# A change to a kernel

A Trainium2 kernel in raw Bass. Each change is traced through the code before it is run; then its result is given, and at the end why.

## The inputs

The reference program's inputs, by name, type and shape:

~~~text
x: float32 [4, 512, 256]
ctx_512: float32 [4, 1601, 128]
L0_attn_Wq: float32 [256, 1024]
L0_attn_Wk: float32 [256, 256]
L0_attn_Wv: float32 [256, 256]
L0_attn_Wconv: float32 [1536, 4]
L0_attn_Wa: float32 [256, 16]
L0_attn_Walpha: float32 [256, 16]
L0_attn_Wb: float32 [256, 4]
L0_attn_A_log: float32 [16]
L0_attn_dt_bias: float32 [16]
L0_attn_norm_w: float32 [64]
L0_attn_Wo: float32 [1024, 256]
L0_xattn_Wq: float32 [256, 256]
L0_xattn_bq: float32 [256]
L0_xattn_Wk: float32 [128, 256]
L0_xattn_bk: float32 [256]
L0_xattn_Wv: float32 [128, 256]
L0_xattn_bv: float32 [256]
L0_ffn_Wr: float32 [8, 256]
L0_ffn_br: float32 [8]
L0_ffn_W1: float32 [8, 1024, 256]
L0_ffn_b1: float32 [8, 1024]
L0_ffn_W2: float32 [8, 256, 1024]
L0_ffn_b2: float32 [8, 256]
L0_ffn_gamma: float32 [256]
L0_ffn_beta: float32 [256]
L1_attn_Wqkv: float32 [768, 256]
L1_attn_bqkv: float32 [768]
L1_attn_Wproj: float32 [256, 256]
L1_attn_bproj: float32 [256]
L1_attn_qn_w: float32 [16]
L1_attn_kn_w: float32 [16]
L1_xattn_Wk: float32 [256, 256]
L1_xattn_bk: float32 [256]
L1_xattn_Wq: float32 [256, 256]
L1_xattn_bq: float32 [256]
L1_xattn_Wv: float32 [256, 256]
L1_xattn_bv: float32 [256]
L1_xattn_Wck: float32 [128, 256]
L1_xattn_bck: float32 [256]
L1_xattn_Wcq: float32 [256, 256]
L1_xattn_bcq: float32 [256]
L1_xattn_Wcv: float32 [128, 256]
L1_xattn_bcv: float32 [256]
L1_xattn_Wp: float32 [256, 256]
L1_xattn_bp: float32 [256]
L1_ffn_W_in: float32 [256, 1024]
L1_ffn_b_in: float32 [1024]
L1_ffn_W_out: float32 [1024, 256]
L1_ffn_b_out: float32 [256]
~~~

## The kernel

This version passes the check below. Parts that the changes do not touch are left out, as marked.

~~~python
from contextlib import ExitStack
import numpy as np
import concourse.bass as bass
from concourse import mybir
F32 = mybir.dt.float32
BF16 = mybir.dt.bfloat16
ALU = mybir.AluOpType
ACT = mybir.ActivationFunctionType
AX = mybir.AxisListType.X
RMAX = bass.bass_isa.ReduceOp.max
P = 128
B, T, D = 4, 512, 256
TT = T // P
NT = B * TT
KD = D // P
# ... lines 16 to 19 left out
PRIMED = 1
HQ, HKV, HK, KW = 16, 4, 64, 4
# ... lines 22 to 31 left out
E, F = 8, 1024
FT = F // P
class Chain:
    def __init__(self, eng, sem, per):
        self.eng, self.sem, self.per, self.n, self.k = eng, sem, per, 0, 0
    def begin(self, n):
        self.n, self.k = n, 0
    def done(self, ins):
        ins.then_inc(self.sem, 1)
        self.k += 1
    def wait(self):
        self.eng.wait_ge(self.sem, self.n * self.per + self.k)
    def link(self, ins):
        self.done(ins)
        self.wait()
    def end(self):
        assert self.k == self.per, (self.sem, self.k)
class Core:
    pass
def bc(ap, shape):
    return ap.to_broadcast(shape)
def tools(nc, ctx, stage):
    def sb(name, shape, dt=F32):
        return ctx.enter_context(nc.sbuf_tensor(f"{stage}_{name}", shape, dt))
    def ps(name, shape, dt=F32):
        return ctx.enter_context(nc.psum_tensor(f"{stage}_{name}", shape, dt))
    def sem(name):
        return nc.alloc_semaphore(f"{stage}_{name}")
    return sb, ps, sem
def constants(nc, k, x_in, ctx):
    sb, ps, sem = tools(nc, ctx, "c")
    k.x = sb("x", [P, NT, D])
    k.ident = sb("ident", [P, P])
# ... lines 65 to 68 left out
    k.ln_eps = sb("ln_eps", [P, 1])
# ... lines 70 to 73 left out
    with nc.Block() as block:
# ... lines 75 to 79 left out
        def _(pool):
            for tile, value in ((k.ident, 0.0), (k.identb, 0.0), (k.mask_kq, 0.0), (k.mask_qk, 0.0), (k.tri, 1.0),
                                (k.ln_eps, LN_EPS), (k.eps, EPS), (k.tiny, 1e-18), (k.one, 1.0)):
                pool.memset(tile[:], value).then_inc(filled, 1)
            pool.wait_ge(filled, 9)
            for tile in (k.ident, k.identb):
# ... lines 86 to 93 left out
class Norm:
    def __init__(self, nc, k, sb, sem):
        self.nc, self.k = nc, k
        self.st = sb("ln_st", [P, TT, 6])
        self.mv = sb("ln_mv", [P, TT, 2])
        self.spare = sb("ln_spare", [P, 1])
        self.lnv = sb("ln_lnv", [P, TT])
        self.rstd = sb("ln_rstd", [P, TT])
        self.xn = sb("ln_xn", [P, TT, D])
        self.xT = sb("ln_xT", [P, KD, T])
        self.s_bn, self.s_mv, self.s_ln, self.s_rstd = (sem(f"ln_{x}") for x in ("bn", "mv", "log", "rstd"))
        self.s_xn, self.s_turned, self.s_xT = (sem(f"ln_{x}") for x in ("xn", "turned", "xT"))
    def stats(self, dve, b, n):
        for t in range(TT):
            dve.bn_stats(self.st[:, t, :], self.k.x[:, b * TT + t, :]).then_inc(self.s_bn, 1)
        dve.wait_ge(self.s_bn, n * TT + TT)
        dve.memset(self.spare[:], 0.0)
        for t in range(TT):
            dve.bn_aggr(self.mv[:, t, :], self.st[:, t, :]).then_inc(self.s_mv, 1)
    def rstd_of(self, act, n):
        act.wait_ge(self.s_mv, n * TT + TT)
        act.activation(self.lnv[:], self.mv[:, :, 1], ACT.Ln, bias=self.k.ln_eps[:]).then_inc(self.s_ln, 1)
        act.wait_ge(self.s_ln, n + 1)
        act.activation(self.rstd[:], self.lnv[:], ACT.Exp, scale=-0.5).then_inc(self.s_rstd, 1)
    def scale(self, dve, b, n):
        dve.wait_ge(self.s_rstd, n + 1)
        for t in range(TT):
            dve.tensor_scalar(self.xn[:, t, :], self.k.x[:, b * TT + t, :], self.mv[:, t, 0:1],
                              self.rstd[:, t:t + 1], ALU.subtract, ALU.mult).then_inc(self.s_xn, 1)
    def turn(self, pe, n, two_banks):
        pe.wait_ge(self.s_xn, n * TT + TT)
        for h in range(KD):
            for t in range(TT):
                pe.transpose(two_banks[:, h, t * P:(t + 1) * P], self.xn[:, t, h * P:(h + 1) * P],
                             self.k.ident[:]).then_inc(self.s_turned, 1)
# ... lines 129 to 134 stand in the diff
        sb, ps, sem = tools(nc, ctx, "ga")
        ln = Norm(nc, k, sb, sem)
        w = sb("w", [P, KD, CW + SMALL])
        taps = sb("taps", [P, 4, KW])
        rows = sb("rows", [P, 2 * G4])
        wo = sb("wo", [P, 2, D])
        wos = sb("wos", [P, 2, D])
        normw = sb("normw", [P, 1])
        cv = sb("cv", [P, 4, T])
# ... lines 144 to 156 left out
        kT = sb("kT", [P, T])
        vT = sb("vT", [HK, T])
# ... lines 159 to 169 left out
        on = sb("on", [P, TT, G4, HK])
        sso, lno, ro = (sb(x, [P, TT * G4]) for x in ("sso", "lno", "ro"))
        oT = sb("oT", [P, 2, TT, P])
        bank = ps("bank", [P, 8, 512])
        s_w, s_t, s_r, s_wo, s_nw = (sem(x) for x in ("w", "taps", "rows", "wo", "normw"))
        s_proj, s_small, s_conv, s_smallc, s_az, s_es, s_l1 = (
            sem(x) for x in ("proj", "small", "conv", "smallc", "az", "es", "l1"))
        s_g, s_G, s_Gc, s_E, s_Ee, s_D, s_De = (sem(x) for x in ("g", "G", "Gc", "E", "Ee", "D", "De"))
        s_silu, s_kvt, s_ssk, s_nk, s_kn, s_v, s_kT, s_kTc = (
            sem(x) for x in ("silu", "kvt", "ssk", "nk", "kn", "v", "kT", "kTc"))
        s_KVw, s_st, s_H, s_W, s_Wm, s_Y, s_X, s_Xs = (
            sem(x) for x in ("KVw", "st", "H", "W", "Wm", "Y", "X", "Xs"))
        s_O, s_o, s_sq, s_ss, s_ro, s_on, s_oT, s_oTc, s_out, s_x = (
            sem(x) for x in ("O", "o", "sq", "ss", "ro", "on", "oT", "oTc", "out", "x"))
        s_Hb, s_zero, s_lag = sem("Hb"), sem("zero"), sem("lag")
        s_gd, s_wos, c_dve, c_act = sem("gd"), sem("wos"), sem("c_dve"), sem("c_act")
        turned = bank[:, 6:8, :]
# ... lines 187 to 189 left out
        st = bank[:, 6:8, :].rearrange("p a (c i f) -> p (a c) i f", c=2, i=2)
# ... lines 191 to 195 left out
        with nc.Block() as block:
            @block.sync
            def _(sp):
                sp.dma_start(normw[:], d["ga_normw"]).then_inc(s_nw, 16)
                with sp.Fori(0, B) as b:
                    with sp.Fori(0, HKV) as j:
# ... lines 202 to 209 left out
                        sp.dma_start(wo[:], d["ga_wo"][j].rearrange("(h p) n -> p h n", p=P)).then_inc(s_wo, 16)
            @block.tensor
            def _(pe):
                pe.sem_inc(s_small, PRIMED)
                def project(n):
                    pe.wait_ge(s_w, n * 16 + 16)
                    for m in (2, 3, 0, 1):
                        M = P if m < 3 else HK
# ... lines 218 to 221 left out
                def attend(n):
# ... lines 223 to 269 left out
                    for r in range(3):
                        X = X0 if r == 0 else X1
# ... lines 272 to 336 left out
            def _(dve):
# ... lines 338 to 345 left out
                def convolve(n, lag):
# ... lines 347 to 350 left out
                    for at, m in enumerate((2, 3, 0, 1)):
                        M = P if m < 3 else HK
                        if lag == 0:
                            dve.wait_ge(s_proj, n * 4 + at + 1)
                            ins = dve.tensor_scalar(cv[0:M, m, :], bank[0:M, m, :], taps[0:M, m, KW - 1:KW], None,
                                                    ALU.mult)
                        else:
                            ins = dve.scalar_tensor_tensor(
# ... lines 359 to 364 left out
                def attend(n):
# ... lines 366 to 399 left out
                    for c in range(TT - 1):
                        if c % 2 == 0:
                            dve.wait_ge(s_De, n * 2 + c // 2 + 1)
                        for q in range(2):
                            ins = dve.tensor_tensor(
# ... lines 405 to 413 left out
                    for c in range(1, TT - 1):
                        for i in range(2):
                            ins = dve.scalar_tensor_tensor(Hs[:, c, i, :], Hs[:, c - 1, i, :],
# ... lines 417 to 478 left out
            def _(act):
# ... lines 480 to 490 left out
                def attend(n):
# ... lines 492 to 499 left out
                    for c in range(TT):
                        ins = act.activation(sq[:, c * HK:(c + 1) * HK], kps[:, c, 0:HK], ACT.Square,
# ... lines 502 to 509 left out
                    for cc in range(2):
                        act.wait_ge(s_D, n * 2 + cc + 1)
                        for q in range(2):
                            for c in range(2):
                                for i in range(2):
                                    h = 2 * i + q
                                    ins = act.activation(Dm[:, cc, q, c, i, :], pair(cc)[:, q, c, i, :], ACT.Exp,
                                                         bias=negG[:, 2 * cc + c, h:h + 1])
                        ins.then_inc(s_De, 1)
                    act.wait_ge(s_kT, n * 4 + 4)
                    for q in range(2):
                        part = slice(q * HK, (q + 1) * HK)
                        ins = act.activation(kTn[part, q], kps[part], ACT.Copy)
                    ins.then_inc(s_kTc, 1)
                    for c in range(TT - 1):
                        act.wait_ge(s_H, n * 3 + c + 1)
                        for q in range(2):
                            part = slice(q * HK, (q + 1) * HK)
                            ins = act.activation(Hb[part, c, :, :, q, :],
# ... lines 529 to 547 left out
def context_attention(nc, k, d):
    ctx = ExitStack()
    with ctx:
        sb, ps, sem = tools(nc, ctx, "ca")
        ln = Norm(nc, k, sb, sem)
# ... lines 553 to 564 left out
        bank = ps("bank", [P, 8, 512])
        s_w, s_c = sem("w"), sem("c")
        s_kp, s_k, s_qp, s_q, s_vp, s_v = (sem(x) for x in ("kp", "k", "qp", "q", "vp", "v"))
        s_S, s_m, s_e, s_tp, s_t, s_o, s_r, s_x = (sem(x) for x in ("S", "m", "e", "tp", "t", "o", "r", "x"))
# ... lines 569 to 572 left out
        with nc.Block() as block:
# ... lines 574 to 585 left out
            def _(pe):
                pe.sem_inc(s_vp, PRIMED)
                pe.wait_ge(s_w, 6 * 16)
                with pe.Fori(0, B) as b:
# ... lines 590 to 626 left out
                    for t in range(TT):
# ... lines 628 to 641 left out
                        for g, (at, count) in enumerate(groups):
                            pe.wait_ge(s_t, (b * TT + t) * 4 + g + 1)
                            if g == 0 and t:
                                pe.wait_ge(s_x, b * TT + t + PRIMED)
# ... lines 646 to 649 left out
                        mm.then_inc(s_o, 1)
            @block.vector
            def _(dve):
                dve.sem_inc(s_x, PRIMED)
                dve.wait_ge(s_w, 6 * 16)
                with dve.Fori(0, B) as b:
# ... lines 656 to 658 left out
                    for g in range(VG):
                        dve.wait_ge(s_vp, b * VG + g + 1 + PRIMED)
                        if g < VG - 1:
                            dve.tensor_tensor(V[:, 2 * g:2 * g + 2, :],
                                              bank[:, vbank[g % 4], :].rearrange("p (a n) -> p a n", a=2),
                                              bc(bv[:].unsqueeze(1), [P, 2, D]), ALU.add).then_inc(s_v, 1)
                        else:
                            dve.tensor_tensor(V[0:CLAST, 2 * g, :], bank[0:CLAST, vbank[g % 4], 0:D], bv[0:CLAST],
                                              ALU.add).then_inc(s_v, 1)
                    def top(t):
                        dve.wait_ge(s_S, b * TT + t + 1)
                        dve.reduce_max(nm[:, t:t + 1], bank[:, 0:4, :].rearrange("p a n -> p (a n)")[:, 0:LC],
                                       axis=AX, negate=True).then_inc(s_m, 1)
                    top(0)
                    for t in range(TT):
# ... lines 674 to 685 left out
                        dve.wait_ge(s_o, b * TT + t + 1)
                        dve.scalar_tensor_tensor(k.x[:, b * TT + t, :], bank[:, 6, 0:D], rinv[:, t:t + 1],
                                                 k.x[:, b * TT + t, :], ALU.mult, ALU.add).then_inc(s_x, 1)
                    dve.wait_ge(s_x, b * TT + TT + PRIMED)
            @block.scalar
            def _(act):
                act.preload_act_table_set(EXP_LN)
                act.wait_ge(s_w, 6 * 16)
                with act.Fori(0, B) as b:
                    for h in range(KD):
                        act.wait_ge(s_kp, b * 2 + h + 1)
                        act.activation(kT[:, h, :], bank[:, 0:4, :].rearrange("p a n -> p (a n)")[:, 0:LC],
                                       ACT.Identity, bias=bk[:, h:h + 1]).then_inc(s_k, 1)
                    ln.rstd_of(act, b)
                    for h in range(KD):
                        act.wait_ge(s_qp, b * 2 + h + 1)
                        act.activation(qT[:, h, :], bank[:, 4 + h, :], ACT.Identity,
                                       bias=bq[:, h:h + 1]).then_inc(s_q, 1)
                    def exps(t):
# ... lines 705 to 707 left out
                        act.activation(Pr[:], bank[:, 0:4, :].rearrange("p a n -> p (a n)")[:, 0:LC], ACT.Exp,
                                       bias=nm[:, t:t + 1], accum_out=rsum[:, t:t + 1]).then_inc(s_e, 1)
                    exps(0)
                    for t in range(TT):
                        for g in (1, 3):
                            at, count = groups[g]
                            kn = P if g == 1 else CLAST
                            act.wait_ge(s_tp, (b * TT + t) * 4 + g + 1)
                            act.wait_ge(s_t, (b * TT + t) * 4 + g)
                            act.activation(PT[0:kn, at:at + count, :],
                                           bank[0:kn, 5, 0:count * P].rearrange("p (a n) -> p a n", n=P),
                                           ACT.Copy).then_inc(s_t, 1)
                        if t + 1 < TT:
                            exps(t + 1)
def experts(nc, k, d):
# ... lines 723 to 729 stand in the diff
        br = sb("br", [P, E])
        b2 = sb("b2", [E, D])
        b1 = [sb(f"b1_{i}", [P, FT]) for i in range(2)]
        gamma, beta = sb("gamma", [P, D]), sb("beta", [P, D])
        iota = sb("iota", [P, E])
        iotaw = sb("iotaw", [P, E], mybir.dt.int32)
        lg = sb("lg", [P, NT, E])
        top = sb("top", [P, NT, E])
        idx = sb("idx", [P, NT, E], mybir.dt.uint32)
        idf = sb("idf", [P, NT, 2])
        dif, ex, de, w1s, w2s = (sb(x, [P, NT]) for x in ("dif", "exp", "den", "w1s", "w2s"))
        oh = sb("oh", [P, 2, NT, E])
        rw = sb("rw", [P, NT, E])
        rT = sb("rT", [E, NT, P])
        W1 = [sb(f"W1_{i}", [P, KD, F]) for i in range(2)]
        W2 = [sb(f"W2_{i}", [P, FT, D]) for i in range(2)]
        hT = [sb(f"hT_{i}", [P, FT, T]) for i in range(2)]
        gst, gmv = sb("gst", [P, NT, 6]), sb("gmv", [P, NT, 2])
# ... lines 748 to 757 stand in the diff
        c_dve = sem("c_dve")
        with nc.Block() as block:
            @block.sync
            def _(sp):
                for tile, name in ((br, "ex_br"), (b2, "ex_b2"), (gamma, "ex_gamma"),
                                   (beta, "ex_beta"), (wr, "ex_wr")):
                    sp.dma_start(tile[:], d[name]).then_inc(s_w, 16)
                def load(e, par):
# ... lines 766 to 770 left out
                with sp.Fori(0, E // 2 - 1) as e2:
                    for par in range(2):
                        sp.wait_ge(s_o, e2 * (2 * B * TT) + (par + 1) * B * TT)
                        load(e2 * 2 + 2 + par, par)
            @block.gpsimd
            def _(pool):
                pool.iota(iotaw[:], pattern=[[1, E]], base=0, channel_multiplier=0).then_inc(s_io, 1)
                pool.wait_ge(s_io, 1)
                pool.tensor_copy(iota[:], iotaw[:]).then_inc(s_io, 1)
# ... lines 780 to 797 stand in the diff
                pe.wait_ge(s_rT, 1)
                for t in range(NT):
                    mm = pe.matmul(bank[:, t // 2, (t % 2) * D:(t % 2 + 1) * D], rT[:, t, :], b2[:],
                                   start=True, stop=True)
                mm.then_inc(s_b2, 1)
                pe.wait_ge(s_acc0, 1)
                with pe.Fori(0, E // 2) as e2:
                    for par in range(2):
                        pe.wait_ge(s_w1[par], e2 * 32 + 32)
                        pe.wait_ge(s_w2[par], e2 * 16 + 16)
                        for b in range(B):
                                u = b % 2
                                n = e2 * (2 * B) + par * B + b
                                for f in range(FT):
                                    if f < 4:
                                        pe.wait_ge(s_hr, n * FT + PRIMED)
                                    else:
                                        pe.wait_ge(s_hr, n * FT + f - 3 + PRIMED)
                                    for h in range(KD):
                                        mm = pe.matmul(bank[:, f % 4, :], W1[par][:, h, f * P:(f + 1) * P],
                                                       xT[:, h, b * T:(b + 1) * T], start=h == 0, stop=h == KD - 1)
                                    mm.then_inc(s_h, 1)
                                pe.wait_ge(s_acc, n * TT + PRIMED)
                                for t in range(TT):
                                    for f in range(FT):
                                        if t == 0:
                                            pe.wait_ge(s_hr, n * FT + f + 1 + PRIMED)
                                        mm = pe.matmul(bank[:, 4 + t, 0:D], hT[u][:, f, t * P:(t + 1) * P],
                                                       W2[par][:, f, :], start=f == 0, stop=f == FT - 1)
# ... lines 827 to 851 stand in the diff
                for t in range(NT):
                    ins = dve.max_index(idx[:, t, :], top[:, t, :], lg[:, t, :])
                own.link(ins)
                own.link(dve.tensor_copy(idf[:], idx[:, :, 0:2]))
                dve.tensor_tensor(dif[:], top[:, :, 1], top[:, :, 0], ALU.subtract).then_inc(s_dif, 1)
                dve.wait_ge(s_ex, 1)
                own.link(dve.tensor_scalar(de[:], ex[:], 1.0, None, ALU.add))
                own.link(dve.reciprocal(w1s[:], de[:]))
                own.link(dve.tensor_tensor(w2s[:], w1s[:], ex[:], ALU.mult))
                dve.wait_ge(s_io, 2)
                for a in range(2):
                    own.link(dve.tensor_tensor(oh[:, a], bc(iota[:].unsqueeze(1), [P, NT, E]),
                                               bc(idf[:, :, a:a + 1], [P, NT, E]), ALU.is_equal))
                for a, ws in enumerate((w1s, w2s)):
                    own.link(dve.tensor_tensor(oh[:, a], oh[:, a], bc(ws[:].unsqueeze(2), [P, NT, E]), ALU.mult))
                dve.tensor_tensor(rw[:], oh[:, 0], oh[:, 1], ALU.add).then_inc(s_rw, 1)
                dve.wait_ge(s_rtp, 1)
                dve.tensor_copy(rT[:], bank[0:E, 0:4, :].rearrange("p a (t q) -> p (a t) q", q=P)).then_inc(s_rT, 1)
                dve.wait_ge(s_b2, 1)
                dve.tensor_tensor(acc[:].rearrange("p t n -> p (t n)"), bank[:].rearrange("p a n -> p (a n)"),
                                  acc[:].rearrange("p t n -> p (t n)"), ALU.add).then_inc(s_acc0, 1)
                dve.wait_ge(s_acc0, 1)
                with dve.Fori(0, E // 2) as e2:
                    for par in range(2):
                        for b in range(B):
                                n = e2 * (2 * B) + par * B + b
                                dve.wait_ge(s_acc, n * TT + PRIMED)
                                for t in range(TT):
                                    dve.wait_ge(s_o, n * TT + t + 1)
                                    tile = b * TT + t
                                    dve.scalar_tensor_tensor(
                                        acc[:, tile, :], bank[:, 4 + t, 0:D],
                                        rw[:, tile, bass.ds(e2 * 2 + par, 1)],
                                        acc[:, tile, :], ALU.mult, ALU.add).then_inc(s_acc, 1)
                dve.wait_ge(s_acc, 2 * B * TT * (E // 2) + PRIMED)
                for t in range(NT):
                    ins = dve.bn_stats(gst[:, t, :], acc[:, t, :])
                own.link(ins)
# ... lines 890 to 910 stand in the diff
                    for par in range(2):
                        for b in range(B):
                                u = b % 2
                                n = e2 * (2 * B) + par * B + b
                                for f in range(FT):
                                    act.wait_ge(s_h, n * FT + f + 1)
                                    act.activation(hT[u][:, f, :], bank[:, f % 4, :], ACT.Relu,
                                                   bias=b1[par][:, f:f + 1])\
                                       .then_inc(s_hr, 1)
                act.wait_ge(s_gmv, 1)
                act.activation(gln[:], gmv[:, :, 1], ACT.Ln, bias=k.ln_eps[:]).then_inc(s_gln, 1)
                act.wait_ge(s_gln, 1)
                act.activation(grs[:], gln[:], ACT.Exp, scale=-0.5).then_inc(s_grs, 1)
class Split:
# ... lines 925 to 943 left out
class Heads:
    ROWS, FULL = 6 * HD, 6 * HD + 3
    def __init__(self, nc, sb, sem, name, keys, causal):
        self.keys, self.causal = keys, causal
        self.tiles = [(at, min(P, keys - at)) for at in range(0, keys, P)]
        self.U = 2 * len(self.tiles)
        parts = -(-keys // 512)
        cuts = [keys * c // parts for c in range(parts + 1)]
        self.chunks = [(cuts[c], cuts[c + 1] - cuts[c]) for c in range(parts)]
        self.NM = TT * 4 * parts
        self.q = [sb(f"{name}_q{u}", [P, 4, T], BF16) for u in range(2)]
        self.k = [sb(f"{name}_k{u}", [P, 4, keys], BF16) for u in range(2)]
        self.V = sb(f"{name}_V", [P, len(self.tiles), H, SH])
        self.y = sb(f"{name}_y", [P, TT, D])
        self.dq = nc.dram_tensor(f"{name}_q_parts", (B, H, 6, HD, T), BF16, kind="Internal").ap()
        self.dk = nc.dram_tensor(f"{name}_k_parts", (B, H, 3, HD, keys), BF16, kind="Internal").ap()
        self.loaded = [sem(f"{name}_loaded{u}") for u in range(2)]
        self.s_const = sem(f"{name}_const")
# ... lines 962 to 969 left out
class Call:
    def __init__(self, kind, g):
        self.kind, self.g, self.u = kind, g, g % 2
class Batch:
    def __init__(self, calls, prep):
        self.calls = [Call(*c) for c in calls]
        self.first = [("max", j) for j in range(self.calls[0].kind.NM)]
        side = len(self.first)
        self.prep_side = {}
        pairs = tiles = 0
        for i, c in enumerate(self.calls):
            c.pair0, c.tile0 = pairs, tiles
            pairs += c.kind.U
            tiles += c.kind.U // 2
            c.turn0, c.turned = side, side + 4
            side += 4
            if i:
                self.calls[i - 1].out0 = side
                side += 1
            maxima = self.calls[i + 1].kind.NM if i + 1 < len(calls) else 0
            c.preps = list(prep[i])
            c.beside0 = side
            c.beside = [("max", j) for j in range(maxima)]
            for at, u in enumerate(c.preps):
                c.beside.insert((at + 1) * maxima // (len(c.preps) + 1) + at, ("prep", u))
            for j, (what, u) in enumerate(c.beside):
                if what == "prep":
                    self.prep_side[u] = side + j
            side += len(c.beside)
        self.calls[-1].out0 = side
        self.sides = side + 1
class Attention:
# ... lines 1002 to 1004 left out
    def __init__(self, k, sb, sem, bank, calls, prep, prep_at):
        self.k, self.bank, self.prep = k, bank, prep
        self.NC = len(calls)
        self.with_prep, self.alone = Batch(calls, prep_at), Batch(calls, [()] * self.NC)
        self.calls = self.alone.calls
        self.NU = sum(c.kind.U for c in self.calls)
        self.NK = self.NU // 2
        self.part = sb("at_part", [P, TT, 4, 4])
        self.mx, self.rest = sb("at_mx", [P, TT * 4]), sb("at_rest", [P, TT * 4])
        self.m3 = sb("at_m3", [P, TT * 4, 3], BF16)
        self.pr = sb("at_pr", [P, self.PROBS, 2, T])
        self.yT = sb("at_yT", [P, T])
        self.rec = sb("at_rec", [P, TT, 4])
        (self.side_full, self.side_free, self.s_m3, self.s_link, self.scored, self.weighed, self.summed,
         self.s_yT, self.s_rec) = (sem(f"at_{x}") for x in (
             "side_full", "side_free", "m3", "link", "scored", "weighed", "summed", "yT", "rec"))
# ... lines 1021 to 1042 left out
        mm = pe.matmul(dst[:, 0:N], c.kind.q[c.u][0:Heads.ROWS, h, t * P:(t + 1) * P],
                       c.kind.k[c.u][0:Heads.ROWS, h, at:at + N], start=True, stop=True)
# ... lines 1045 to 1136 left out
    def dve_max(self, dve, s0, side, c, step):
        t, h, chunk, _, N = self.maximum_of(c, step)
        dve.wait_ge(self.side_full, s0 + (side + 1))
        dve.reduce_max(self.part[:, t, h, chunk:chunk + 1], self.bank[:, 4 + side % self.SIDES, 0:N],
                       axis=AX).then_inc(self.side_free, 1)
    def dve_turn(self, dve, b, s0, i, c):
        n = b * (self.NC * self.LINKS) + i * self.LINKS
        dve.wait_ge(self.side_free, s0 + c.turn0)
        dve.reduce_max(self.mx[:], self.part[:, :, :, 0:len(c.kind.chunks)].rearrange("p t h c -> p (t h) c"),
                       axis=AX, negate=True).then_inc(self.s_link, 1)
# ... lines 1147 to 1210 left out
    def sp_load(self, sp, b, i, ahead=False, fresh=False):
        c = self.calls[i]
        for before in self.calls:
# ... lines 1214 to 1219 left out
class Project:
    def __init__(self, nc, k, sb, sem, bank, name, yT):
        self.k, self.bank, self.yT = k, bank, yT
        self.w, self.bias = sb(f"{name}_w", [P, KD, D]), sb(f"{name}_b", [P, D])
        self.s_w, self.s_t, self.s_c, self.s_p, self.s_b, self.s_x = (
            sem(f"{name}_{x}") for x in ("w", "t", "c", "p", "b", "x"))
# ... lines 1226 to 1251 left out
class SelfPrep:
# ... lines 1253 to 1256 left out
    def __init__(self, nc, k, sb, sem, heads):
        self.k, self.heads = k, heads
        self.ln = Norm(nc, k, sb, sem)
        self.w, self.bias = sb("w", [P, KD, 3 * D]), sb("bias", [P, 3 * D])
        self.nw = sb("nw", [P, 2 * D])
        self.qk, self.sq = sb("qk", [P, TT, 2 * D]), sb("sq", [P, TT, 2 * D])
        self.ss, self.lg, self.rs = (sb(x, [P, TT, 2 * H]) for x in ("ss", "lg", "rs"))
        self.nv = sb("nv", [P, TT, D])
        self.full = sb("full", [P, 2 * KD, T])
        self.parts = sb("parts", [P, KD, 3, 2, T], BF16)
        self.s_w, self.s_ss, self.s_lg, self.s_rs, self.s_pool, self.s_values = (
            sem(x) for x in ("w", "ss", "lg", "rs", "pool", "values"))
        self.stored = [sem(f"stored{half}") for half in range(KD)]
# ... lines 1270 to 1280 left out
        ln = self.ln
# ... lines 1282 to 1373 left out
        sb, ps, sem = tools(nc, ctx, "sa")
        bank = ps("bank", [P, 8, 512])
# ... lines 1376 to 1449 left out
class CrossPrep:
# ... lines 1451 to 1455 left out
    def __init__(self, nc, k, sb, sem, own, con):
        self.k, self.own, self.con = k, own, con
        self.ln = Norm(nc, k, sb, sem)
        self.w = sb("w", [P, KD, 4 * D])
        self.wc = sb("wc", [P, 2 * D])
        self.bcol = sb("bcol", [P, KD, 4])
        self.brow = sb("brow", [P, 2, D])
        self.cT = sb("cT", [P, LC])
        self.N = 3 * T + LC
        self.full = sb("full", [P, self.N])
        self.parts = sb("parts", [P, 3, self.N], BF16)
        self.nv, self.ncv = sb("nv", [P, TT, D]), sb("ncv", [P, CT, D])
        self.s_w, self.s_c, self.s_split, self.s_values = (sem(x) for x in ("w", "c", "split", "values"))
        self.stored = [sem(f"stored{half}") for half in range(KD)]
# ... lines 1470 to 1483 left out
        ln, w, wc, cT = self.ln, self.w, self.wc, self.cT
# ... lines 1485 to 1575 left out
        last = self.TURN + self.HALF + self.OWN_V + self.CON_V - 1
# ... lines 1577 to 1583 left out
def cross_attention(nc, k, d):
    ctx = ExitStack()
    with ctx:
        sb, ps, sem = tools(nc, ctx, "xa")
        bank = ps("bank", [P, 8, 512])
        own = Heads(nc, sb, sem, "own", T, True)
# ... lines 1590 to 1598 left out
        with nc.Block() as block:
# ... lines 1600 to 1624 left out
            def _(pool):
                pool.sem_inc(prep.s_split, PRIMED)
# ... lines 1627 to 1632 left out
            def _(pe):
# ... lines 1634 to 1641 left out
                with pe.Fori(0, B - 1) as b:
                    pe.wait_ge(pr.s_x, b + PRIMED)
                    batch(b, at.with_prep)
                pe.wait_ge(pr.s_x, B - 1 + PRIMED)
                batch(B - 1, at.alone)
            @block.vector
            def _(dve):
                dve.sem_inc(pr.s_x, PRIMED)
# ... lines 1650 to 1653 left out
                def batch(b, order):
                    at.dve_batch(dve, b, at.before(b), order)
                    dve.wait_ge(at.side_free, at.before(b) + order.sides)
                    dve.tensor_tensor(own.y[:], own.y[:], con.y[:], ALU.add).then_inc(s_y, 1)
                    pr.dve(dve, b, b)
                with dve.Fori(0, B - 1) as b:
# ... lines 1660 to 1662 left out
            def _(act):
                act.sem_inc(prep.s_values, PRIMED)
# ... lines 1665 to 1668 left out
                prep.act_values(act, 0, at.side_free, at.alone_done)
                with act.Fori(0, B - 1) as b:
                    at.act_batch(act, b, at.with_prep)
                    act.wait_ge(at.summed, b * at.NK + at.NK)
                    prep.act_values(act, b + 1, at.side_free, at.done(b))
                at.act_batch(act, B - 1, at.alone)
def quantized_ffn(nc, k, d):
    ROUND = 1.5 * 2.0 ** 23
# ... lines 1677 to 1683 stand in the diff
        wo = sb("wo", [P, FT, D])
        bi = sb("bi", [P, FT])
        bo = sb("bo", [P, D])
        am, cl, rc, sc, isc = (sb(x, [P, 2, FT]) for x in ("am", "cl", "rc", "sc", "isc"))
        xm, xmf, xa = sb("xm", [P, 1]), sb("xmf", [P, 4]), sb("xa", [P, 1])
        xs, xis = sb("xs", [P, 1]), sb("xis", [P, 1])
        ha, hmf, hs, his = sb("ha", [P, 1]), sb("hmf", [P, 4]), sb("hs", [P, 1]), sb("his", [P, 1])
        hm = sb("hm", [P, B * FT])
        hm1 = sb("hm1", [P, 1])
# ... lines 1693 to 1706 stand in the diff
            @block.gpsimd
            def _(pool):
                pool.wait_ge(s_xm, 1)
                pool.partition_all_reduce(xa[:], xm[:], P, RMAX).then_inc(s_xa, 1)
                pool.wait_ge(s_hm1, 1)
                pool.partition_all_reduce(ha[:], hm1[:], P, RMAX).then_inc(s_ha, 1)
            def scales(own, dve, amax, floor_to, rec, scale, inv, top):
                own.link(dve.tensor_scalar(floor_to, amax, 1e-8, None, ALU.max))
# ... lines 1715 to 1738 stand in the diff
                            pe.wait_ge(s_g, i - 3)
                        for h in range(KD):
                            mm = pe.matmul(bank[:, 4 + i % 4, :], wiq[:, h, f * P:(f + 1) * P],
# ... lines 1742 to 1749 stand in the diff
                        mm = pe.matmul(bank[:, t % 8, 0:D], hT[:, t // TT, f, (t % TT) * P:(t % TT + 1) * P],
                                       wo[:, f, :], start=f == 0, stop=f == FT - 1)
# ... lines 1752 to 1796 stand in the diff
                                   apply_absolute_value=True).then_inc(s_hm, 1)
                dve.wait_ge(s_hm, B * FT)
                dve.reduce_max(hm1[:], hm[:], axis=AX).then_inc(s_hm1, 1)
                for t in range(TT * B // 4):
                    own.link(dve.tensor_tensor(k.x[:, 4 * t:4 * t + 4, :], k.x[:, 4 * t:4 * t + 4, :],
# ... lines 1802 to 1823 stand in the diff
                        i = b * FT + f
                        act.wait_ge(s_h, i + 1)
                        act.activation(hT[:, b, f, :], bank[:, 4 + i % 4, :], ACT.Gelu, bias=bi[:, f:f + 1],
                                       scale=isf[:, f:f + 1]).then_inc(s_g, 1)
STAGES = [gated_attention, context_attention, experts, self_attention, cross_attention, quantized_ffn]
def program(nc, d, out, stages):
    k = Core()
    ctx = ExitStack()
# ... lines 1832 to 1845 left out
def layout(i):
# ... lines 1847 to 1865 left out
    d["ca_bq"], d["ca_bk"] = (f[f"L0_xattn_b{x}"].reshape(KD, P).T for x in "qk")
    d["ca_bv"] = np.tile(f["L0_xattn_bv"], (P, 1))
    d["ex_wr"] = f["L0_ffn_Wr"].T.reshape(KD, P, E).transpose(1, 0, 2)
# ... lines 1869 to 1903 left out
~~~

## The check

Each version is built for the chip and then run in the instruction-level simulator with its race detector on. The run must end, and the outputs must be finite and agree with the reference within bounds. A version can fail by a data race, a semaphore race, a deadlock, NaN or inf, wrong values, a read of memory that it has not written, or a refusal by the build. The simulator fills memory that was never written with NaN and refuses most reads of bytes that still belong to an earlier tile.

## Change 1, to the kernel above

~~~diff
--- before.py
+++ after.py
@@ -129,6 +129,43 @@
     def keep(self, dve, n, two_banks):
         dve.wait_ge(self.s_turned, n * TT * KD + TT * KD)
         dve.tensor_copy(self.xT[:], two_banks[:]).then_inc(self.s_xT, 1)
+class WholeNorm:
+    def __init__(self, k, sb, sem, xn, xT, banks):
+        self.k, self.xn, self.xT, self.banks = k, xn, xT, banks
+        self.st, self.mv = sb("ln_st", [P, NT, 6]), sb("ln_mv", [P, NT, 2])
+        self.lnv, self.rstd_, self.spare = sb("ln_lnv", [P, NT]), sb("ln_rstd", [P, NT]), sb("ln_spare", [P, 1])
+        self.s_bn, self.s_mv, self.s_ln, self.s_rstd, self.s_xn, self.s_turned, self.s_xT = (
+            sem(f"ln_{x}") for x in ("bn", "mv", "log", "rstd", "xn", "turned", "xT"))
+    def stats(self, dve):
+        for t in range(NT):
+            dve.bn_stats(self.st[:, t, :], self.k.x[:, t, :]).then_inc(self.s_bn, 1)
+        dve.wait_ge(self.s_bn, NT)
+        for t in range(NT):
+            dve.bn_aggr(self.mv[:, t, :], self.st[:, t, :]).then_inc(self.s_mv, 1)
+    def rstd(self, act):
+        act.wait_ge(self.s_mv, NT)
+        act.activation(self.lnv[:], self.mv[:, :, 1], ACT.Ln, bias=self.k.ln_eps[:]).then_inc(self.s_ln, 1)
+        act.wait_ge(self.s_ln, 1)
+        act.activation(self.rstd_[:], self.lnv[:], ACT.Exp, scale=-0.5).then_inc(self.s_rstd, 1)
+    def scale(self, dve):
+        dve.wait_ge(self.s_rstd, 1)
+        for t in range(NT):
+            dve.tensor_scalar(self.xn[:, t, :], self.k.x[:, t, :], self.mv[:, t, 0:1], self.rstd_[:, t:t + 1],
+                              ALU.subtract, ALU.mult).then_inc(self.s_xn, 1)
+    def two_banks(self, b):
+        return self.banks[:, 2 * (b % 2):2 * (b % 2) + 2, :]
+    def turn(self, pe, b):
+        pe.wait_ge(self.s_xn, (b + 1) * TT)
+        if b >= 2:
+            pe.wait_ge(self.s_xT, b - 1)
+        for h in range(KD):
+            for t in range(TT):
+                mm = pe.transpose(self.two_banks(b)[:, h, t * P:(t + 1) * P],
+                                  self.xn[:, b * TT + t, h * P:(h + 1) * P], self.k.ident[:])
+        mm.then_inc(self.s_turned, 1)
+    def keep(self, dve, b):
+        dve.wait_ge(self.s_turned, b + 1)
+        dve.tensor_copy(self.xT[:, :, b * T:(b + 1) * T], self.two_banks(b)).then_inc(self.s_xT, 1)
 def gated_attention(nc, k, d):
     ctx = ExitStack()
     with ctx:
@@ -723,7 +760,6 @@
     ctx = ExitStack()
     with ctx:
         sb, ps, sem = tools(nc, ctx, "ex")
-        ln = Norm(nc, k, sb, sem)
         xT = sb("xT", [P, KD, NT * P])
         acc = sb("acc", [P, NT, D])
         wr = sb("wr", [P, KD, E])
@@ -748,10 +784,11 @@
         gln, grs = sb("gln", [P, NT]), sb("grs", [P, NT])
         spare = sb("spare", [P, 1])
         bank = ps("bank", [P, 8, 512])
+        ln = WholeNorm(k, sb, sem, acc, xT, bank[:, 4:8, :])
         s_w = sem("w")
         s_w1, s_w2 = ([sem(f"{x}_{i}") for i in range(2)] for x in ("w1", "w2"))
-        s_keep, s_lg, s_lgs, s_rw, s_rtp, s_rT, s_b2, s_acc0 = (
-            sem(x) for x in ("keep", "lg", "lgs", "rw", "rtp", "rT", "b2", "acc0"))
+        s_beta, s_lg, s_rw, s_rtp, s_rT, s_b2, s_acc0 = (
+            sem(x) for x in ("beta", "lg", "rw", "rtp", "rT", "b2", "acc0"))
         s_dif, s_ex, s_io = sem("dif"), sem("ex"), sem("iota")
         s_h, s_hr, s_o, s_acc = sem("h"), sem("hr"), sem("o"), sem("acc")
         s_gmv, s_gln, s_grs = sem("gmv"), sem("gln"), sem("grs")
@@ -780,18 +817,16 @@
             @block.tensor
             def _(pe):
                 pe.wait_ge(s_w, 5 * 16)
-                with pe.Fori(0, B) as b:
-                    pe.wait_ge(s_keep, b + PRIMED)
-                    ln.turn(pe, b, bank[:, 6:8, :])
-                    pe.wait_ge(ln.s_xT, b + 1)
-                    pe.wait_ge(s_lgs, b + PRIMED)
-                    for t in range(TT):
-                        for h in range(KD):
-                            mm = pe.matmul(bank[:, 5, t * E:(t + 1) * E], ln.xT[:, h, t * P:(t + 1) * P], wr[:, h, :],
-                                           start=h == 0, stop=h == KD - 1)
-                    mm.then_inc(s_lg, 1)
+                for b in range(B):
+                    ln.turn(pe, b)
+                for t in range(NT):
+                    if t % TT == 0:
+                        pe.wait_ge(ln.s_xT, t // TT + 1)
+                    for h in range(KD):
+                        mm = pe.matmul(bank[:, 0, t * E:(t + 1) * E], xT[:, h, t * P:(t + 1) * P], wr[:, h, :],
+                                       start=h == 0, stop=h == KD - 1)
+                mm.then_inc(s_lg, 1)
                 pe.wait_ge(s_rw, 1)
-                pe.wait_ge(s_keep, B + PRIMED)
                 for t in range(NT):
                     mm = pe.transpose(bank[0:E, t // 4, (t % 4) * P:(t % 4 + 1) * P], rw[:, t, :], k.ident[:])
                 mm.then_inc(s_rtp, 1)
@@ -827,25 +862,18 @@
                                     mm.then_inc(s_o, 1)
             @block.vector
             def _(dve):
-                dve.sem_inc(s_keep, PRIMED)
-                dve.sem_inc(s_lgs, PRIMED)
                 dve.sem_inc(s_acc, PRIMED)
-                own = Chain(dve, c_dve, 17)
+                own = Chain(dve, c_dve, 14)
                 dve.wait_ge(s_w, 5 * 16)
-                with dve.Fori(0, B) as b:
-                    ln.stats(dve, b, b)
-                    ln.scale(dve, b, b)
-                    ln.keep(dve, b, bank[:, 6:8, :])
-                    dve.wait_ge(ln.s_xT, b + 1)
-                    dve.tensor_copy(xT[:, :, bass.ds(b * T, T)], ln.xT[:])
-                    dve.tensor_copy(acc[:, bass.ds(b * TT, TT), :], ln.xn[:]).then_inc(s_keep, 1)
-                    dve.wait_ge(s_lg, b + 1)
-                    dve.tensor_tensor(lg[:, bass.ds(b * TT, TT), :],
-                                      bank[:, 5, 0:TT * E].rearrange("p (t e) -> p t e", e=E),
-                                      bc(br[:].unsqueeze(1), [P, TT, E]), ALU.add).then_inc(s_lgs, 1)
-                    dve.wait_ge(s_keep, b + 1 + PRIMED)
+                ln.stats(dve)
+                ln.scale(dve)
+                for b in range(B):
+                    ln.keep(dve, b)
                 own.begin(0)
-                dve.wait_ge(s_lgs, B + PRIMED)
+                dve.wait_ge(s_lg, 1)
+                own.link(dve.tensor_tensor(lg[:], bank[:, 0, 0:NT * E].rearrange("p (t e) -> p t e", e=E),
+                                           bc(br[:].unsqueeze(1), [P, NT, E]), ALU.add))
+                dve.tensor_tensor(k.x[:], k.x[:], bc(beta[:].unsqueeze(1), [P, NT, D]), ALU.add).then_inc(s_beta, 1)
                 for t in range(NT):
                     ins = dve.max(top[:, t, :], lg[:, t, :])
                 own.link(ins)
@@ -890,21 +918,24 @@
                 for t in range(NT):
                     ins = dve.bn_aggr(gmv[:, t, :], gst[:, t, :])
                 ins.then_inc(s_gmv, 1)
+                dve.wait_ge(s_gmv, 1)
+                for t in range(NT):
+                    ins = dve.scalar_tensor_tensor(acc[:, t, :], acc[:, t, :], gmv[:, t, 0:1], gamma[:],
+                                                   ALU.subtract, ALU.mult)
+                own.link(ins)
+                dve.wait_ge(s_beta, 1)
                 dve.wait_ge(s_grs, 1)
                 for t in range(NT):
-                    ins = dve.tensor_scalar(acc[:, t, :], acc[:, t, :], gmv[:, t, 0:1], grs[:, t:t + 1],
-                                            ALU.subtract, ALU.mult)
+                    ins = dve.scalar_tensor_tensor(k.x[:, t, :], acc[:, t, :], grs[:, t:t + 1], k.x[:, t, :],
+                                                   ALU.mult, ALU.add)
                 own.link(ins)
-                own.link(dve.tensor_tensor(acc[:], acc[:], bc(gamma[:].unsqueeze(1), [P, NT, D]), ALU.mult))
-                own.link(dve.tensor_tensor(acc[:], acc[:], bc(beta[:].unsqueeze(1), [P, NT, D]), ALU.add))
-                own.link(dve.tensor_tensor(k.x[:], k.x[:], acc[:], ALU.add))
+                own.end()
             @block.scalar
             def _(act):
                 act.sem_inc(s_hr, PRIMED)
                 act.preload_act_table_set(EXP_LN)
                 act.wait_ge(s_w, 5 * 16)
-                with act.Fori(0, B) as b:
-                    ln.rstd_of(act, b)
+                ln.rstd(act)
                 act.wait_ge(s_dif, 1)
                 act.activation(ex[:], dif[:], ACT.Exp).then_inc(s_ex, 1)
                 with act.Fori(0, E // 2) as e2:
@@ -1677,7 +1708,6 @@
     ctx = ExitStack()
     with ctx:
         sb, ps, sem = tools(nc, ctx, "qf")
-        ln = Norm(nc, k, sb, sem)
         xq = sb("xq", [P, KD, NT * P])
         wi = sb("wi", [P, FT, D])
         wiq = sb("wiq", [P, KD, F])
@@ -1693,14 +1723,16 @@
         isf = sb("isf", [P, FT])
         hT = sb("hT", [P, B, FT, T])
         bank = ps("bank", [P, 8, 512])
-        s_w, s_keep, s_wt, s_wtc = sem("w"), sem("keep"), sem("wt"), sem("wtc")
+        xn = hT[:].rearrange("p b f t -> p (b f t)")[:, 0:NT * D].rearrange("p (t n) -> p t n", n=D)
+        ln = WholeNorm(k, sb, sem, xn, xq, bank[:, 4:8, :])
+        s_w, s_wi, s_keep, s_wt, s_wtc = sem("w"), sem("wi"), sem("keep"), sem("wt"), sem("wtc")
         s_xm, s_xa, s_xq, s_is, s_h, s_g, s_hm, s_hm1, s_ha, s_hq, s_o, s_x = (
             sem(x) for x in ("xm", "xa", "xq", "is", "h", "g", "hm", "hm1", "ha", "hq", "o", "x"))
         c_dve = sem("c_dve")
         with nc.Block() as block:
             @block.sync
             def _(sp):
-                sp.dma_start(wi[:], d["qf_wi"].rearrange("(f p) n -> p f n", p=P)).then_inc(s_w, 16)
+                sp.dma_start(wi[:], d["qf_wi"].rearrange("(f p) n -> p f n", p=P)).then_inc(s_wi, 16)
                 sp.dma_start(wo[:], d["qf_wo"].rearrange("(f p) n -> p f n", p=P)).then_inc(s_w, 16)
                 sp.dma_start(bi[:], d["qf_bi"]).then_inc(s_w, 16)
                 sp.dma_start(bo[:], d["qf_bo"]).then_inc(s_w, 16)
@@ -1715,24 +1747,20 @@
                 own.link(dve.reciprocal(rec, floor_to))
                 dve.tensor_scalar(inv, floor_to, 1.0 / top, None, ALU.mult)
                 own.link(dve.tensor_scalar(scale, rec, top, None, ALU.mult))
-            def quantize(own, dve, x, scale, low, high):
-                own.link(dve.tensor_scalar(x, x, scale, ROUND, ALU.mult, ALU.add))
-                own.link(dve.tensor_scalar(x, x, ROUND, high, ALU.subtract, ALU.min))
-                own.link(dve.tensor_scalar(x, x, low, None, ALU.max))
             @block.tensor
             def _(pe):
-                with pe.Fori(0, B) as b:
-                    pe.wait_ge(s_keep, b + PRIMED)
-                    ln.turn(pe, b, bank[:, 6:8, :])
                 pe.wait_ge(s_wt, 1)
                 for f in range(FT):
                     for h in range(KD):
                         mm = pe.transpose(bank[:, 2 * h + f // 4, (f % 4) * P:(f % 4 + 1) * P],
                                           wi[:, f, h * P:(h + 1) * P], k.ident[:])
                 mm.then_inc(s_wtc, 1)
+                for b in range(B):
+                    ln.turn(pe, b)
+                pe.wait_ge(ln.s_xT, B)
                 pe.wait_ge(s_wtc, 2)
-                pe.wait_ge(s_xq, 1)
                 for b in range(B):
+                    pe.wait_ge(s_xq, b + 1)
                     for f in range(FT):
                         i = b * FT + f
                         if i >= 4:
@@ -1742,8 +1770,7 @@
                                            xq[:, h, b * T:(b + 1) * T], start=h == 0, stop=h == KD - 1)
                         mm.then_inc(s_h, 1)
                 for t in range(NT):
-                    if t % TT == 0:
-                        pe.wait_ge(s_hq, t // TT + 1)
+                    pe.wait_ge(s_hq, t + 1)
                     if t >= 8:
                         pe.wait_ge(s_x, t - 7)
                     for f in range(FT):
@@ -1752,45 +1779,40 @@
                     mm.then_inc(s_o, 1)
             @block.vector
             def _(dve):
-                dve.sem_inc(s_keep, PRIMED)
-                own = Chain(dve, c_dve, 34)
-                with dve.Fori(0, B) as b:
-                    ln.stats(dve, b, b)
-                    ln.scale(dve, b, b)
-                    ln.keep(dve, b, bank[:, 6:8, :])
+                own = Chain(dve, c_dve, 64)
+                own.begin(0)
+                def weight(w, a):
+                    own.link(dve.reduce_max(am[:, a], w[:], axis=AX, apply_absolute_value=True))
+                    scales(own, dve, am[:, a], cl[:, a], rc[:, a], sc[:, a], isc[:, a], 127.0)
+                    for f in range(FT):
+                        ins = dve.tensor_scalar(w[:, f, :], w[:, f, :], sc[:, a, f:f + 1], ROUND, ALU.mult, ALU.add)
+                    own.link(ins)
+                    own.link(dve.tensor_scalar(w[:], w[:], ROUND, 127.0, ALU.subtract, ALU.min))
+                    return dve.tensor_scalar(w[:], w[:], -128.0, None, ALU.max)
+                dve.wait_ge(s_wi, 16)
+                weight(wi, 0).then_inc(s_wt, 1)
+                ln.stats(dve)
+                ln.scale(dve)
+                for b in range(B):
+                    ln.keep(dve, b)
                     dve.wait_ge(ln.s_xT, b + 1)
-                    dve.tensor_copy(xq[:, :, bass.ds(b * T, T)], ln.xT[:])
-                    dve.reduce_max(xmf[:, bass.ds(b, 1)], ln.xT[:], axis=mybir.AxisListType.XY,
+                    dve.reduce_max(xmf[:, b:b + 1], xq[:, :, b * T:(b + 1) * T], axis=mybir.AxisListType.XY,
                                    apply_absolute_value=True).then_inc(s_keep, 1)
-                    dve.wait_ge(s_keep, b + 1 + PRIMED)
-                own.begin(0)
-                dve.wait_ge(s_keep, B + PRIMED)
+                dve.wait_ge(s_keep, B)
                 dve.reduce_max(xm[:], xmf[:], axis=AX).then_inc(s_xm, 1)
-                dve.wait_ge(s_w, 64)
-                dve.reduce_max(am[:, 0], wi[:], axis=AX, apply_absolute_value=True)
-                own.link(dve.reduce_max(am[:, 1], wo[:], axis=AX, apply_absolute_value=True))
-                scales(own, dve, am[:], cl[:], rc[:], sc[:], isc[:], 127.0)
-                for f in range(FT):
-                    for w, a in ((wi, 0), (wo, 1)):
-                        ins = dve.tensor_scalar(w[:, f, :], w[:, f, :], sc[:, a, f:f + 1], ROUND, ALU.mult, ALU.add)
-                own.link(ins)
-                for w in (wi, wo):
-                    ins = dve.tensor_scalar(w[:], w[:], ROUND, 127.0, ALU.subtract, ALU.min)
-                own.link(ins)
-                own.link(dve.tensor_scalar(wo[:], wo[:], -128.0, None, ALU.max))
-                dve.tensor_scalar(wi[:], wi[:], -128.0, None, ALU.max).then_inc(s_wt, 1)
+                dve.wait_ge(s_xa, 1)
+                scales(own, dve, xa[:], xm[:], xis[:], xs[:], his[:], 32767.0)
+                dve.tensor_scalar(isf[:], isc[:, 0], his[:], None, ALU.mult).then_inc(s_is, 1)
+                for b in range(B):
+                    x = xq[:, :, b * T:(b + 1) * T]
+                    own.link(dve.tensor_scalar(x, x, xs[:], ROUND, ALU.mult, ALU.add))
+                    own.link(dve.tensor_scalar(x, x, ROUND, 32767.0, ALU.subtract, ALU.min))
+                    dve.tensor_scalar(x, x, -32768.0, None, ALU.max).then_inc(s_xq, 1)
+                dve.wait_ge(s_w, 48)
+                own.link(weight(wo, 1))
                 for f in range(FT):
                     ins = dve.tensor_scalar(wo[:, f, :], wo[:, f, :], isc[:, 1, f:f + 1], None, ALU.mult)
                 own.link(ins)
-                dve.wait_ge(s_wtc, 1)
-                dve.tensor_copy(wiq[:], bank[:, 0:4, :].rearrange("p (h a) n -> p h (a n)", h=KD)).then_inc(s_wtc, 1)
-                dve.wait_ge(s_xa, 1)
-                scales(own, dve, xa[:], xm[:], xis[:], xs[:], his[:], 32767.0)
-                dve.tensor_scalar(isf[:], isc[:, 0], his[:], None, ALU.mult).then_inc(s_is, 1)
-                flat = xq[:].rearrange("p h n -> p (h n)")
-                quantize(own, dve, flat, xs[:], -32768.0, 32767.0)
-                own.link(dve.memset(xm[:], 0.0))
-                dve.memset(xm[:], 0.0).then_inc(s_xq, 1)
                 for i in range(B * FT):
                     dve.wait_ge(s_g, i + 1)
                     dve.reduce_max(hm[:, i:i + 1], hT[:, i // FT, i % FT, :], axis=AX,
@@ -1802,22 +1824,29 @@
                                                bc(bo[:].unsqueeze(1), [P, 4, D]), ALU.add))
                 dve.wait_ge(s_ha, 1)
                 scales(own, dve, ha[:], hmf[:, 0:1], hmf[:, 1:2], hs[:], his[:], 32767.0)
-                for b in range(B):
-                    h = hT[:, b].rearrange("p f n -> p (f n)")
+                def output(t):
+                    dve.wait_ge(s_o, t + 1)
+                    dve.tensor_tensor(k.x[:, t, :], bank[:, t % 8, 0:D], k.x[:, t, :], ALU.add).then_inc(s_x, 1)
+                BEHIND = 3
+                for t in range(NT):
+                    h = hT[:, t // TT, :, (t % TT) * P:(t % TT + 1) * P]
                     own.link(dve.tensor_scalar(h, h, hs[:], ROUND, ALU.mult, ALU.add))
                     own.link(dve.tensor_scalar(h, h, ROUND, 32767.0, ALU.subtract, ALU.min))
-                    own.link(dve.tensor_scalar(h, h, -32768.0, his[:], ALU.max, ALU.mult))
-                    dve.memset(xm[:], 0.0).then_inc(s_hq, 1)
-                for t in range(NT):
-                    dve.wait_ge(s_o, t + 1)
-                    dve.tensor_tensor(k.x[:, t, :], bank[:, t % 8, 0:D], k.x[:, t, :], ALU.add).then_inc(s_x, 1)
+                    dve.tensor_scalar(h, h, -32768.0, his[:], ALU.max, ALU.mult).then_inc(s_hq, 1)
+                    if t >= BEHIND:
+                        output(t - BEHIND)
+                for t in range(NT - BEHIND, NT):
+                    output(t)
                 dve.wait_ge(s_x, NT)
                 own.end()
             @block.scalar
             def _(act):
                 act.preload_act_table_set(EXP_LN)
-                with act.Fori(0, B) as b:
-                    ln.rstd_of(act, b)
+                act.wait_ge(s_wtc, 1)
+                act.activation(wiq[:], bank[:, 0:4, :].rearrange("p (h a) n -> p h (a n)", h=KD), ACT.Copy)\
+                   .then_inc(s_wtc, 1)
+                ln.rstd(act)
+                act.wait_ge(s_w, 48)
                 act.wait_ge(s_is, 1)
                 for b in range(B):
                     for f in range(FT):
~~~

### Trace

**Step 1. The hunks in order.**
- New class `WholeNorm`: statistics of all 16 tiles at once, xn and xT in caller buffers, two bank pairs, seven semaphores.
- Experts setup: `Norm` goes, `WholeNorm(k, sb, sem, acc, xT, bank[:, 4:8, :])` comes. `s_keep` and `s_lgs` go, `s_beta` comes.
- Experts PE: unrolled turns, logits in bank 0 columns 0 to 127, one `s_lg`.
- Experts DVE head: chain length 14, one logits add, beta added to `k.x` early.
- Experts tail and ACT: two `scalar_tensor_tensor` passes, `own.end()`, `ln.rstd(act)`.
- FFN setup: `xn` is a view of `hT`, and `wi` gets its own `s_wi`.
- FFN PE: weight transposes first, then turns, `s_xq` per b, `s_hq` per t.
- FFN DVE: chain length 64, `weight`, xq quantized per b, outputs three tiles behind.
- FFN ACT: copies `wiq`, then rstd, then waits `s_w` 48.

**Step 2. WholeNorm banks.** `two_banks(0)` is banks 4,5, `two_banks(1)` is 6,7, and b=2 returns to 4,5. Could turn 2 overwrite banks that keep 0 still reads? `pe.wait_ge(self.s_xT, b - 1)` asks for 1 at b=2 (keep 0 complete) and 2 at b=3. The single `s_turned` increment sits on the eighth transpose. The Trainium skill's TensorE page says matmuls complete in program order and that a transpose is a matmul, so value b+1 covers all eight. The bank rule is closed by those two waits.

**Step 3. WholeNorm data.** Sixteen `bn_stats` raise `s_bn` to 16 and DVE waits 16. Sixteen `bn_aggr` raise `s_mv` to 16 and ACT waits 16. `s_ln` 1 precedes Exp, and `s_rstd` 1 precedes `scale`. The old `memset(self.spare)` wrote nothing needed by another instruction; its removal leaves `wait_ge(self.s_bn, NT)`, which orders the producer. Turn b waits (b+1)*4 on `s_xn`: 4, 8, 12, 16, the tiles it reads. Each keep has shape [P,2,512] on both sides.

**Step 4. Experts logits.** For t=0, 4, 8, 12 PE waits `s_xT` 1, 2, 3, 4. Bank 0 receives t*8 to t*8+8, ending at 128 of 512 columns. Each `start` opens a group only after the previous one has stopped, so cleared bits cost no partial sum. DVE waits `s_lg` 1 before reading. The rw transposes into banks 0 to 3 follow `s_rw`, which follows that read on linked instructions. The b2 matmuls use all eight banks; keep 3 was covered by `s_xT` 4. No uncovered bank remains.

**Step 5. Early beta.** Does `k.x[:] + beta` overtake `scale`, which reads `k.x`? DVE has waited `s_turned` up to 4 and `s_lg`, and turn 3 waited `s_xn` 16, so those reads are complete. `beta` arrived under `s_w` 80. The later read of `k.x` has `dve.wait_ge(s_beta, 1)`.

**Step 6. acc.** `scale` writes xn straight into acc, replacing the copy. The PE turns read it and are complete before `acc0` adds b2. Values match the old xn seed.

**Step 7. Experts chain.** Links: logits 1, max 2, max_index 3, idf 4, de 5, reciprocal 6, w2s 7, two compares 9, two multiplies 11, bn_stats 12, gamma pass 13, final 14. `end` sees 14. The old constant 17 exceeded its links, but there was no `end` and n was 0, so it never entered a wait value.

**Step 8. Experts tail.** `s_gmv` 1 is waited before `gmv[:, t, 0:1]` is a scalar. The result is (acc-mean)*gamma, then times grs, plus x+beta, which equals the old formula. grs is waited with `s_grs`. ACT only reads gmv meanwhile. Operands are fp32 in SBUF, two tensors and one [P,1] scalar.

**Step 9. FFN loads and first weight.** `s_wi` reaches 16 for wi, and `s_w` totals 3*16=48 for wo, bi, bo. In `weight(wi, 0)` every dependent operation follows a link, and the last carries `s_wt`. In `scales`, `inv` is unlinked but precedes the linked `scale`; ordered completion is the premise of the last-instruction link, and the skill's strict FIFO for VectorE supports it.

**Step 10. s_wtc.** PE raises it to 1 after 16 transposes into banks 0 to 3. ACT waits 1, copies to `wiq` and raises it to 2. PE waits 2 before matmuls. Could two increments meet one wait? ACT's increment depends on PE's, so the order is fixed. ACT reads banks 0 to 3 while PE and DVE use 4 to 7. A PSUM source is legal for ScalarE, and Copy is in every table set.

**Step 11. xn inside hT.** NT*D=4096 elements, equal to FT*T=4096, exactly `hT[:, 0]`. Does Gelu overwrite xn before a transpose reads it? PE waits `ln.s_xT` 4 before its first FFN matmul, and ACT waits `s_h` 1. All transposes are complete by then. Conversely `scale` writes these bytes before the turns.

**Step 12. Scale of x.** Each keep is waited, then reduced into `xmf[:, b:b+1]`; `s_keep` reaches 4 and is waited. Pool reads xm after `s_xm`, and `scales` overwrites xm after `s_xa`. `isf` reads isc and his, both complete, and ACT waits `s_is`.

**Step 13. xq per b.** Two links and a third operation raising `s_xq` to b+1. PE waits 1, 2, 3, 4. DVE writes columns of b+1 while PE reads those of b: interleaved by h but disjoint bytes. The `s_keep` wait ended the reduces.

Matmul i uses bank 4+i%4. At i=4 it waits `s_g` 1, at i=31 it waits 28. Good.

**Step 14. FFN chain.** wi 1+3+1+1=6; x scales 9; four times two is 17; wo with its final link 24; isc multiply 25; four bo adds 29; ha scales 32; sixteen times two is 64. `end` sees 64.

**Step 15. Outputs.** At t=0 h is [P,8,128] and `s_hq` becomes 1; PE reads only that slice. At t=3 DVE waits `s_o` 1. PE at t=8 waits `s_x` 1, raised by output 0 inside loop trip 3. At t=11 DVE waits `s_o` 9, which needs `s_hq` 9 and `s_x` 1, both met. Trip 15 runs output 12, then 13, 14, 15 follow. PE t=15 waits `s_x` 8, met by output 7 in trip 10. No cycle forms. Banks 4 to 7 are free of Gelu reads, because `s_hq` follows all `s_g` waits. `wo` is linked before the first `s_hq`.

**Step 16. FFN start order.** DVE weight, PE transposes, ACT copy, then ACT waits `s_mv`; DVE reaches `scale` and waits `s_rstd`; PE waits `s_xn`. Each wait has an earlier independent producer.

**Step 17. Resources.** Semaphores: experts lose two and gain one, FFN gains `s_wi`, so the total is unchanged. SBUF shrinks by two 4 KiB buffers per stage, less under 1 KiB of larger statistics. Every removed name (`s_lgs`, `ln.xT`, `quantize`) has no printed reader left.

**Step 18. Weighing.** No fault was found. The riskiest access is `xn` aliased on `hT[:, 0]`, closed by `pe.wait_ge(ln.s_xT, B)` ahead of the matmuls whose `s_h` gates Gelu. Some risk remains in how interleaved strided ranges are judged. The forecast is that the version passes.

Verdict before the run: it passes the check (chance of passing: 86 in 100).

### Result

The version passed the check.

## Why change 1 passed

A near version failed with a data race:

~~~text
RaceCondition: Single-core race (core 0)
READ(qf_bi) without proper synchronization with prior op WRITE(qf_bi) that updates qf_w to 32, but this READ only waited on qf_w >= 0 since its last clear or decrement (464 increments before that are not counted). The prior op is SDMA packets on HWDGE queue of SP (qSPDynamicHW) engines 0,1,2,3,4,5,6,7,8,9,10,11,12,13,14,15 (#530 on engine 0).
Prior Instruction I-16166 :  SP DMACopy out=[dt.float32@qf_bi_set:[[8, 128], [1, 8]]] in=[dt.float32@in_qf_bi_set:[[8, 128], [1, 8]]] queue=qSPDynamicHW mode=Copy oob_is_err=True cce_op=AluOpType.bypass single_packet=False ant_dge_precooked=True  update:S[qf_w]+=16
[cut]
~~~

From that version to this one:

~~~diff
--- before.py
+++ after.py
@@ -1847,4 +1847,5 @@
                    .then_inc(s_wtc, 1)
                 ln.rstd(act)
+                act.wait_ge(s_w, 48)
                 act.wait_ge(s_is, 1)
                 for b in range(B):
~~~

The change could most easily have broken at the Gelu bias `bi`. Before it, DVE ran `dve.wait_ge(s_w, 64)` ahead of the instruction that raised `s_is`, so ACT's `act.wait_ge(s_is, 1)` also covered the load of `bi`.

Now `isf` is computed and `s_is` raised after only `dve.wait_ge(s_wi, 16)`. DVE's `dve.wait_ge(s_w, 48)` comes later, before `weight(wo, 1)`, so `s_is` says nothing about `bi`. PE's `s_h` does not either, since its first matmuls need `s_wt`, `s_xn`, `s_xT`, `s_wtc` and `s_xq` only.

`act.wait_ge(s_w, 48)` closes it. Three loads share `s_w`, so 48 is the full total and `bi` has landed.

The near version lacks exactly that line. Its message names `WRITE(qf_bi)`, which updates `qf_w` to 32 (`bi` is the second load after `wo`), and a read that waited only on `qf_w >= 0`. The cut message does not name the reader, but the only instruction in the printed stage that reads `bi` is the Gelu activation with `bias=bi[:, f:f + 1]`. The rule, a wait on the load's semaphore before use, comes from the message and from the DMA skill page.

On a chip. No chip run of this version is shown, and a pass in the simulator leaves that open.

The trace in hindsight. The forecast was right, but the deciding risk was never closed. Step 1 lists that ACT "waits `s_w` 48" and step 9 totals it as 3*16=48, yet no step asks who orders the read of `bi`. Step 12 mentions only that "ACT waits `s_is`", which no longer covers that load. Step 18 ranks the `xn` alias as riskiest; that alias is sound as traced, with 4096 elements on both sides. The recounts of 14 and 64 chain links hold, as do the `s_o`, `s_hq` and `s_x` values. The pass also settles, for the checker, step 18's doubt about interleaved strided ranges.

To carry over. When a load moves to its own semaphore or a wait moves later on one engine, list every other engine that relied on that wait through a chained semaphore, and find the line that now orders each of its reads, small bias tiles included.
